# A change to a kernel

A Trainium2 kernel in Tile for eight cores. Each change is traced through the code before it is run; then its result is given, and at the end why.

## The inputs

From the reference program:

~~~python
kernel_name = 'mk_recurrent_d1_jaxref_r4_aa4fe6'
_drawn_inputs = setup_float32
def setup_float32(seed: int=0):
    np.random.seed(seed)
    _w = jnp.asarray
    def _L0_attn_setup():
        import jax, jax.numpy as jnp
        import numpy as np
        D_MODEL = 512
        N_HEADS = 16
        SEQ_LEN = 512
        BATCH = 2
        BIAS_MAX = 8.0
        def alibi_bias(n_heads, seq_len, dtype):
            pos = jnp.arange(1 - seq_len, 1, dtype=dtype)
            m = jnp.arange(1, n_heads + 1, dtype=dtype) * (BIAS_MAX / n_heads)
            slopes = 1.0 / 2.0 ** m
            return pos[None, :] * slopes[:, None]
        key = jax.random.key(0)
        k1, k2, k3 = jax.random.split(key, 3)
        s = 1.0 / np.sqrt(D_MODEL)
        x = jax.random.normal(k1, (BATCH, SEQ_LEN, D_MODEL), dtype=jnp.float32)
        Wqkv = jax.random.normal(k2, (3 * D_MODEL, D_MODEL), dtype=jnp.float32) * s
        b_qkv = jnp.zeros((3 * D_MODEL,), dtype=jnp.float32)
        Wout = jax.random.normal(k3, (D_MODEL, D_MODEL), dtype=jnp.float32) * s
        b_out = jnp.zeros((D_MODEL,), dtype=jnp.float32)
        return {'x': x, 'Wqkv': Wqkv, 'b_qkv': b_qkv, 'Wout': Wout, 'b_out': b_out}
    _L0_attn_in = _L0_attn_setup()
    def _L0_ffn_setup():
        import jax, jax.numpy as jnp
        import numpy as np
        DIM = 512
        HIDDEN = 2048
        NUM_EXPERTS = 2
        BATCH, SEQ = (4, 256)
        key = jax.random.key(0)
        k1, k2, k3, k4 = jax.random.split(key, 4)
        x = jax.random.normal(k1, (BATCH, SEQ, DIM), dtype=jnp.float32)
        w_router = jax.random.normal(k2, (NUM_EXPERTS, DIM), dtype=jnp.float32) * (1.0 / np.sqrt(DIM))
        w_fc = jax.random.normal(k3, (NUM_EXPERTS, HIDDEN, DIM), dtype=jnp.float32) * (1.0 / np.sqrt(DIM))
        w_proj = jax.random.normal(k4, (NUM_EXPERTS, DIM, HIDDEN), dtype=jnp.float32) * (1.0 / np.sqrt(HIDDEN))
        return {'x': x, 'w_router': w_router, 'w_fc': w_fc, 'w_proj': w_proj}
    _L0_ffn_in = _L0_ffn_setup()
    _d = {'L0_attn_x': _L0_attn_in['x'], 'L0_attn_Wqkv': _L0_attn_in['Wqkv'], 'L0_attn_b_qkv': _L0_attn_in['b_qkv'], 'L0_attn_Wout': _L0_attn_in['Wout'], 'L0_attn_b_out': _L0_attn_in['b_out'], 'L0_ffn_w_router': _L0_ffn_in['w_router'], 'L0_ffn_w_fc': _L0_ffn_in['w_fc'], 'L0_ffn_w_proj': _L0_ffn_in['w_proj']}
    _x0 = _d['L0_attn_x']
    _d['L0_attn_x'] = jax.random.normal(jax.random.fold_in(jax.random.key(0), 1), (8, 512, 512), dtype=_x0.dtype)
    del _x0
    return _d
def setup_float32(seed=0):
    import zlib
    import numpy as np
    out = dict(_drawn_inputs(seed))
    spreads = {'L0_attn_b_qkv': (0.0, 0.1), 'L0_attn_b_out': (0.0, 0.1)}
    factors = {}
    for name, (base, spread) in spreads.items():
        noise = np.random.default_rng([zlib.crc32(name.encode()), seed]).standard_normal(out[name].shape)
        drawn = base * np.exp(spread * noise) if base else spread * noise
        out[name] = jnp.asarray(drawn.astype(out[name].dtype))
    for name, factor in factors.items():
        out[name] = (out[name] * factor).astype(out[name].dtype)
    return out
def setup_inputs():
    return {k: jnp.asarray(v).astype(jnp.bfloat16) for k, v in setup_float32(0).items()}
~~~

## The kernel

This version passes the check below.

~~~python
import numpy as np
import concourse.bass as bass
from concourse import mybir
from concourse.kernels.custom_comms.operand import get_peer_info
from concourse.libnrt import PhysicalAddress
from concourse.replica_groups import logical_to_physical_core_id
BF = mybir.dt.bfloat16
F32 = mybir.dt.float32
F16 = mybir.dt.float16
I32 = mybir.dt.int32
ACT = mybir.ActivationFunctionType
ALU = mybir.AluOpType
AX = mybir.AxisListType
ET = mybir.EngineType
H = 16
NS = 640
def input_shard_spec():
    return {"L0_attn_x": (("core_a", "core_b", "hbm"), None, None)}
def _qwidth(h):
    return 128 if h < 2 else 256 if h < 4 else 512
def _exp_pieces():
    cols, table = {}, []
    for h in range(H):
        slope = 2.0 ** (-(h + 1) * 0.5)
        R = _qwidth(h)
        for kt in range(4):
            for a in range(0, 512, R):
                if a + R <= 128 * kt:
                    continue
                cols[h, kt, a] = len(table)
                k = 128 * kt + np.arange(128)
                table.append(slope * (k - (a + R / 2)))
    return cols, np.stack(table, 1).astype(np.float32)
TBLK = {0: [0, 4], 1: [0, 1, 3, 4], 2: [0, 1, 2, 3, 4], 3: [0, 1, 2, 3, 4]}
def kernel(tc, ins, outs):
    nc = tc.nc
    x, wqkv, bqkv = ins["L0_attn_x"], ins["L0_attn_Wqkv"], ins["L0_attn_b_qkv"]
    wout, bout = ins["L0_attn_Wout"], ins["L0_attn_b_out"]
    wr, wfc, wproj = ins["L0_ffn_w_router"], ins["L0_ffn_w_fc"], ins["L0_ffn_w_proj"]
    out = outs[0]
    V, S, G, PE = nc.vector, nc.scalar, nc.gpsimd, nc.tensor
    ecols, etab = _exp_pieces()
    NE = etab.shape[1]
    p = np.arange(128)
    tok = p[:, None] + 128 * np.arange(4)[None, :]
    blk = p[:, None] + 128 * np.arange(5)[None, :]
    thr = np.tile(np.array([[128.0, 256.0, 384.0]]), (128, 1))
    f32c = np.concatenate([etab, 639.0 - tok, blk, thr], 1).astype(np.float32)
    f16c = np.concatenate([np.eye(128), (p[:, None] < p[None, :])], 1).astype(np.float16)
    f32d = nc.inline_tensor(f32c, name="f32c")
    f16d = nc.inline_tensor(f16c, name="f16c")
    from contextlib import ExitStack
    with ExitStack() as st:
        cst = st.enter_context(tc.sbuf_pool(name="cst", bufs=1))
        wrk = st.enter_context(tc.sbuf_pool(name="wrk", bufs=2))
        psum = st.enter_context(tc.psum_pool(name="psum", bufs=1))
        def ps(tag, bufs, dtype=F32, shape=(128, 512)):
            return psum.tile(list(shape), dtype, name=tag, tag=tag, bufs=bufs)
        x_sb = cst.tile([128, 4, 512], BF, name="x_sb")
        for t in range(4):
            (nc.sync if t % 2 == 0 else S).dma_start(out=x_sb[:, t, :], in_=x[0, t * 128 : (t + 1) * 128, :])
        fc = cst.tile([128, f32c.shape[1]], F32, name="fc")
        hc = cst.tile([128, f16c.shape[1]], F16, name="hc")
        bqk = cst.tile([8, 128], BF, name="bqk")
        wr2 = cst.tile([2, 512], BF, name="wr2")
        brow = cst.tile([1, 1024], BF, name="brow")
        idb = cst.tile([128, 128], BF, name="idb")
        pm = cst.tile([2, 128], BF, name="pm")
        ones16 = cst.tile([128, 128], F16, name="ones16")
        onesb = cst.tile([128, 128], BF, name="onesb")
        zrow = cst.tile([128, 512], BF, name="zrow")
        sched = tc.manual_schedule(engines={ET.PE, ET.Pool, ET.SP})
        sched.__enter__()
        G.dma_start(out=wr2[:], in_=wr[:, :])
        G.dma_start(out=bqk[:], in_=bqkv[0:1024].rearrange("(t p) -> t p", p=128))
        G.memset(pm[:], 1.0)
        G.affine_select(out=pm[:], in_=pm[:], pattern=[[0, 128]], compare_op=ALU.is_ge, fill=-1.0, base=0, channel_multiplier=-1)
        G.memset(idb[:], 1.0)
        G.affine_select(out=idb[:], in_=idb[:], pattern=[[1, 128]], compare_op=ALU.is_equal, fill=0.0, base=0, channel_multiplier=-1)
        G.dma_start(out=brow[:, 0:512], in_=bqkv[1024:1536].unsqueeze(0))
        G.dma_start(out=hc[:], in_=f16d[:, :])
        G.dma_start(out=fc[:], in_=f32d[:, :])
        G.dma_start(out=brow[:, 512:1024], in_=bout[:].unsqueeze(0))
        G.memset(onesb[:], 1.0)
        G.memset(ones16[:], 1.0)
        G.memset(zrow[:], 0.0)
        ebias = fc[:, 0:NE]
        c639 = fc[:, NE : NE + 4]
        cblk = fc[:, NE + 4 : NE + 9]
        cthr = fc[:, NE + 9 : NE + 12]
        id16 = hc[:, 0:128]
        tri16 = hc[:, 128:256]
        epst = cst.tile([128, 1], F32, name="epst")
        V.memset(epst[:], 1e-5)
        warm = cst.tile([128, 512], BF, name="warm")
        V.memset(warm[:], 0.0)
        wact = cst.tile([128, 1], F32, name="wact")
        S.activation(out=wact[:], in_=epst[:], func=ACT.Sqrt)
        woT = cst.tile([128, 4, 512], BF, name="woT")
        wfT = cst.tile([128, 2 * 4 * 2048], BF, name="wfT")
        wpT = cst.tile([128, 2 * 16 * 512], BF, name="wpT")
        xs = cst.tile([128, 4, NS], BF, name="xs")
        qT = [cst.tile([128, 512], BF, name=f"qT{g}") for g in range(4)]
        kT = [cst.tile([128, 512], BF, name=f"kT{g}") for g in range(4)]
        v_sb = cst.tile([128, 4, 512], BF, name="v_sb")
        s_sb = cst.tile([128, 4, 512], BF, name="s_sb")
        ctxT = [cst.tile([128, 512], BF, name=f"ctxT{g}") for g in range(4)]
        ppT = [cst.tile([128, 512], BF, name=f"ppT{b}") for b in range(5)]
        hw = cst.tile([128, 4], F32, name="hw")
        early = late = cst
        dpool = st.enter_context(tc.tile_pool(name="dram", bufs=1, space=bass.MemoryType.DRAM))
        xs_d = dpool.tile([NS, 512], BF, name="xs_d")
        r0 = cst.tile([128, 4096], BF, name="r0", tag="r0")
        r1 = cst.tile([128, 4096], BF, name="r1", tag="r1")
        wqT = [v.rearrange("p (k n) -> p k n", k=4) for v in (r0[:, 0:2048], r0[:, 2048:4096], r1[:, 0:2048])]
        xnTa = r1[:, 2048:4096].rearrange("p (k n) -> p k n", k=4)
        for i, a, b in ((0, 128, 256), (1, 128, 256), (2, 0, 512), (0, 256, 512), (1, 256, 512), (0, 0, 128), (1, 0, 128)):
            nc.sync.dma_start_transpose(out=wqT[i][:, :, a:b], in_=wqkv[i * 512 + a : i * 512 + b, :])
        wf4 = wfT[:].rearrange("p (e k n) -> p e k n", e=2, k=4)
        wp4 = wpT[:].rearrange("p (e j n) -> p e j n", e=2, j=16)
        def load_fc(e):
            for q in range(4):
                r = slice(q * 512, q * 512 + 512)
                nc.sync.dma_start_transpose(out=wf4[:, e, :, r], in_=wfc[e, r, :])
        def load_proj(e, qs=(0, 1, 2, 3)):
            for q in qs:
                r = slice(q * 512, q * 512 + 512)
                nc.sync.dma_start_transpose(out=wp4[:, e, q * 4 : q * 4 + 4, :], in_=wproj[e, :, r])
        load_fc(0)
        xn = early.tile([128, 4, 512], BF, name="xn")
        mv = early.tile([128, 4, 2], F32, name="mv")
        rstd = early.tile([128, 4], F32, name="rstd")
        for i in range(9):
            w = ps("av", 2)
            PE.matmul(w[:], lhsT=warm[:, 0:128], rhs=warm[:], start=True, stop=True)
        wdp = ps("s", 4)
        PE.matmul(wdp[:], lhsT=pm[:], rhs=wr2[:], start=True, stop=True)
        wd = wdp[:]
        bvb = cst.tile([128, 512], BF, name="bvb")
        bob = cst.tile([128, 512], BF, name="bob")
        bqkT = cst.tile([128, 8], F32, name="bqkT")
        def bn(t):
            st6 = wrk.tile([128, 6], F32, name="st6")
            V.bn_stats(out=st6[:], in_=x_sb[:, t, :])
            V.bn_aggr(out=mv[:, t, :], in_=st6[:])
            S.activation(out=rstd[:, t : t + 1], in_=mv[:, t, 1:2], func=ACT.Sqrt, bias=epst[:])
        tps = {}
        def norm(t):
            V.reciprocal(out=rstd[:, t : t + 1], in_=rstd[:, t : t + 1])
            V.tensor_scalar(
                out=xn[:, t, :], in0=x_sb[:, t, :], scalar1=mv[:, t, 0:1], scalar2=rstd[:, t : t + 1],
                op0=ALU.subtract, op1=ALU.mult,
            )
            tps[t] = tp = ps("hp", 2, BF)
            for k in range(4):
                PE.transpose(tp[:, k * 128 : (k + 1) * 128], xn[:, t, k * 128 : (k + 1) * 128], idb[:])
            for i in range(2):
                w = ps("av", 2)
                PE.matmul(w[:], lhsT=warm[:, 0:128], rhs=warm[:], start=True, stop=True)
        def tcopy(t):
            S.copy(out=xnTa[:, :, t * 128 : (t + 1) * 128], in_=tps[t][:].rearrange("p (k q) -> p k q", k=4))
        dl = early.tile([128, 4], F32, name="dl")
        e0 = early.tile([128, 4], F16, name="e0")
        ne0 = early.tile([128, 4], F32, name="ne0")
        sc = early.tile([128, 5], F32, name="sc")
        sci = early.tile([128, 5], I32, name="sci")
        eoi = cst.tile([128, 3], I32, name="eoi")
        sc16 = early.tile([128, 4], F16, name="sc16")
        with tc.manual_schedule(engines={ET.DVE, ET.Activation}):
            bn(0)
            bn(1)
            norm(0)
            bn(2)
            tcopy(0)
            norm(1)
            bn(3)
            tcopy(1)
            norm(2)
            tcopy(2)
            norm(3)
            tcopy(3)
            for t in range(4):
                junk = wrk.tile([128, 512], F32, name="th")
                V.scalar_tensor_tensor(
                    out=junk[:], in0=x_sb[:, t, :], scalar=mv[:, t, 0:1], in1=wd[:], op0=ALU.subtract, op1=ALU.mult,
                    accum_out=dl[:, t : t + 1],
                )
            S.activation(out=wact[:], in_=rstd[:, 3:4], func=ACT.Exp)
            V.tensor_tensor(out=dl[:], in0=dl[:], in1=rstd[:], op=ALU.mult)
            V.tensor_scalar(out=e0[:], in0=dl[:], scalar1=0.0, scalar2=None, op0=ALU.is_ge)
            V.tensor_scalar(out=ne0[:], in0=dl[:], scalar1=0.0, scalar2=None, op0=ALU.is_lt)
            V.tensor_tensor(out=sc[:, 0:4], in0=ne0[:], in1=c639, op=ALU.mult)
        bps = ps("av", 2, BF)
        PE.transpose(bps[:, 0:8], bqk[:], idb[0:8, 0:8])
        V.tensor_copy(out=bqkT[:], in_=bps[:, 0:8])
        bb = ps("av", 2)
        PE.matmul(bb[:], lhsT=onesb[0:1, :], rhs=brow[:, 0:512], start=True, stop=True)
        S.copy(out=bvb[:], in_=bb[:])
        def val(t):
            a = ps("av", 2)
            for k in range(4):
                PE.matmul(a[:], lhsT=xnTa[:, k, t * 128 : (t + 1) * 128], rhs=wqT[2][:, k, :], start=k == 0, stop=k == 3)
            V.tensor_tensor(out=v_sb[:, t, :], in0=a[:], in1=bvb[:], op=ALU.add)
        def qk(g, parts=(0, 1)):
            for which in parts:
                dst = (qT, kT)[which]
                a = ps("hp", 2)
                o = g * 128
                for k in range(4):
                    PE.matmul(a[:], lhsT=wqT[which][:, k, o : o + 128], rhs=xnTa[:, k, :], start=k == 0, stop=k == 3)
                bc = bqkT[:, which * 4 + g : which * 4 + g + 1]
                V.tensor_scalar(out=dst[g][:], in0=a[:], scalar1=bc, scalar2=None, op0=ALU.add)
        scale = 32.0 ** -0.5
        pts = {}
        later = []
        def do_later(n):
            for f, c in later[:n]:
                f(c)
            del later[:n]
        pending = []
        def flush():
            while pending:
                pt = pending.pop()
                G.affine_select(
                    out=pt[:, :, 0:128], in_=pt[:, :, 0:128], pattern=[[0, 4], [1, 128]], compare_op=ALU.is_ge, fill=0.0,
                    base=0, channel_multiplier=-1,
                )
        def scores(g, kt):
            flush()
            q0 = 128 * kt
            pt = late.tile([128, 4, 512 - q0], BF, name=f"pt{kt}", bufs=2)
            sps = [ps("s", 4) for i in range(4)]
            for i in range(4):
                r = slice(32 * i, 32 * i + 32)
                PE.matmul(sps[i][:, q0:512], lhsT=kT[g][r, q0 : q0 + 128], rhs=qT[g][r, q0:512], start=True, stop=True)
            for i in range(4):
                h = 4 * g + i
                R = _qwidth(h)
                for a in range(0, 512, R):
                    lo, hi = max(a, q0), a + R
                    if hi <= lo:
                        continue
                    c = ecols[h, kt, a]
                    S.activation(
                        out=pt[:, i, lo - q0 : hi - q0], in_=sps[i][:, lo:hi], func=ACT.Exp, bias=ebias[:, c : c + 1], scale=scale
                    )
            pending.append(pt)
            pts[g, kt] = pt
        def av(g):
            flush()
            cp = ps("av", 2)
            dp = ps("av", 2)
            for kt in range(4):
                for i in range(4):
                    r = slice(32 * i, 32 * i + 32)
                    PE.matmul(dp[r, 128 * kt : 512], lhsT=onesb[:, 0:32], rhs=pts[g, kt][:, i, :], start=kt == 0, stop=kt == 3, tile_position=(0, 32 * i))
            for kt in range(4):
                for i in range(4):
                    h = 4 * g + i
                    r = slice(32 * i, 32 * i + 32)
                    PE.matmul(cp[r, 128 * kt : 512], lhsT=v_sb[:, kt, h * 32 : h * 32 + 32], rhs=pts[g, kt][:, i, :], start=kt == 0, stop=kt == 3, tile_position=(0, 32 * i))
            dsb = wrk.tile([128, 512], F32, name="dsb")
            csb = wrk.tile([128, 512], F32, name="csb")
            S.copy(out=dsb[:], in_=dp[:])
            S.copy(out=csb[:], in_=cp[:])
            def piece(c):
                r = slice(c * 128, c * 128 + 128)
                V.reciprocal(out=dsb[:, r], in_=dsb[:, r])
                G.tensor_tensor(out=ctxT[g][:, r], in0=csb[:, r], in1=dsb[:, r], op=ALU.mult)
            later.extend((piece, c) for c in range(4))
        def outproj(t):
            a = ps("s", 4)
            for g in range(4):
                PE.matmul(a[:], lhsT=ctxT[g][:, t * 128 : (t + 1) * 128], rhs=woT[:, g, :], start=g == 0, stop=g == 3)
            V.tensor_tensor(out=s_sb[:, t, :], in0=a[:], in1=bob[:], op=ALU.add)
            V.tensor_scalar(out=s_sb[:, t, :], in0=s_sb[:, t, :], scalar1=hw[:, t : t + 1], scalar2=None, op0=ALU.mult)
        def slots():
            rp = ps("av", 2)
            for t in range(4):
                for tt in range(t + 1):
                    PE.matmul(
                        rp[:, t : t + 1], lhsT=tri16 if tt == t else ones16[:], rhs=e0[:, tt : tt + 1], start=tt == 0, stop=tt == t
                    )
            for tt in range(4):
                PE.matmul(rp[:, 4:5], lhsT=ones16[:], rhs=e0[:, tt : tt + 1], start=tt == 0, stop=tt == 3)
            V.tensor_tensor(out=sc[:, 0:4], in0=sc[:, 0:4], in1=rp[:, 0:4], op=ALU.add)
            V.tensor_tensor(out=sc[:, 4:5], in0=cblk[:, 0:1], in1=rp[:, 4:5], op=ALU.add)
            V.tensor_copy(out=sci[:], in_=sc[:])
            eo = early.tile([128, 3], F32, name="eo")
            V.tensor_scalar(out=eo[:], in0=cthr, scalar1=rp[:, 4:5], scalar2=8192.0, op0=ALU.is_ge, op1=ALU.mult)
            V.tensor_copy(out=eoi[:], in_=eo[:])
            V.tensor_copy(out=sc16[:], in_=sc[:, 0:4])
            scat = []
            for t in range(5):
                scat.append(G.indirect_dma_start(
                    out=xs_d[:, :], out_offset=bass.IndirectOffsetOnAxis(ap=sci[:, t : t + 1], axis=0),
                    in_=xn[:, t, :] if t < 4 else zrow[:], in_offset=None,
                ))
            for i in range(5):
                for j in range(i):
                    tc.declare_no_dep(scat[i].ins, scat[j].ins, reason="every slot is written once")
        with tc.manual_schedule(engines={ET.DVE}):
            qk(1, (0,))
            slots()
            qk(1, (1,))
        val(0)
        scores(1, 0)
        val(1)
        val(2)
        scores(1, 1)
        qk(2)
        scores(1, 2)
        val(3)
        scores(1, 3)
        qk(3)
        scores(2, 0)
        qk(0)
        av(1)
        scores(2, 1)
        load_proj(0, (0,))
        nc.sync.dma_start_transpose(out=xs[:, :, :], in_=xs_d[:, :])
        load_proj(0, (1, 2, 3))
        load_fc(1)
        load_proj(1)
        nc.sync.dma_start_transpose(out=woT[:, :, :], in_=wout[:, :])
        scb = early.tile([128, 4, 128], F16, name="scb")
        G.tensor_copy(out=scb[:], in_=sc16[:].unsqueeze(2).to_broadcast([128, 4, 128]))
        def unpermuter():
            ab = early.tile([128, 4], F32, name="ab")
            V.tensor_scalar(out=ab[:], in0=dl[:], scalar1=-1.0, scalar2=None, op0=ALU.mult)
            V.tensor_tensor(out=ab[:], in0=ab[:], in1=dl[:], op=ALU.min)
            S.activation(out=ab[:], in_=ab[:], func=ACT.Exp)
            V.tensor_scalar(out=ab[:], in0=ab[:], scalar1=2.0, scalar2=2.0, op0=ALU.mult, op1=ALU.add)
            V.reciprocal(out=hw[:], in_=ab[:])
            bb = ps("av", 2)
            PE.matmul(bb[:], lhsT=onesb[0:1, :], rhs=brow[:, 512:1024], start=True, stop=True)
            S.copy(out=bob[:], in_=bb[:])
            srp = ps("av", 2)
            for t in range(4):
                PE.matmul(srp[:, t * 128 : (t + 1) * 128], lhsT=scb[:, t, :], rhs=id16, start=True, stop=True)
            srow = early.tile([128, 512], F16, name="srow")
            V.tensor_copy(out=srow[:], in_=srp[:])
            for b in range(5):
                V.tensor_scalar(out=ppT[b][:], in0=srow[:], scalar1=cblk[:, b : b + 1], scalar2=None, op0=ALU.is_equal)
        big = cst
        recv = []
        for i in range(4):
            rt = cst.tile([128, 4096 if i < 2 else 3584], BF, name=f"r{i}", tag=f"r{i}")[:, 0:3584]
            recv.append(rt.rearrange("p (r d) -> p r d", r=7) if i < 2 else rt.rearrange("p (r t d) -> p r t d", r=7, t=2))
        eoff = {0: 0, 4: 8192}
        for i, b in enumerate((1, 2, 3)):
            eoff[b] = nc.values_load(
                eoi[0:1, i : i + 1], engines=[ET.PE], min_val=0, max_val=8192,
                skip_runtime_bounds_check_because="a comparison result times 8192",
            )
        ysb, asb, yps = {}, {}, {}
        for b in range(5):
            ysb[b] = late.tile([128, 512], BF, name=f"y{b}")
        def fcg(b, jg):
            if jg == 0:
                asb[b] = late.tile([128, 16, 128], BF, name="a_sb", bufs=2)
            hp = ps("hp", 2)
            for jj in range(4):
                j = jg * 4 + jj
                for k in range(4):
                    PE.matmul(
                        hp[:, jj * 128 : (jj + 1) * 128], lhsT=wfT[:, bass.ds(eoff[b] + (k * 2048 + j * 128), 128)],
                        rhs=xs[:, k, b * 128 : (b + 1) * 128], start=k == 0, stop=k == 3,
                    )
            hv = hp[:].rearrange("p (j q) -> p j q", j=4)
            lr = wrk.tile([128, 4, 128], BF, name="lr")
            lm = wrk.tile([128, 4, 128], BF, name="lm")
            if b in (2, 3) or jg % 2:
                S.activation(out=lr[:], in_=hv, func=ACT.Abs, scale=0.5)
            else:
                V.tensor_scalar(out=lr[:], in0=hv, scalar1=0.5, scalar2=None, op0=ALU.mult)
            V.tensor_tensor(out=lm[:], in0=hv, in1=lr[:], op=ALU.max)
            G.tensor_tensor(out=asb[b][:, jg * 4 : jg * 4 + 4, :], in0=lm[:], in1=lm[:], op=ALU.mult)
        def proj(b, j0, j1, c0=0, c1=512):
            if j0 == 0:
                yps[b, c0] = ps("av", 2)
            yp = yps[b, c0]
            do_later(2)
            for j in range(j0, j1):
                PE.matmul(yp[:, 0 : c1 - c0], lhsT=asb[b][:, j, :], rhs=wpT[:, bass.ds(eoff[b] + (j * 512 + c0), c1 - c0)], start=j == 0, stop=j == 15)
            if j1 == 16:
                if c0 == 256:
                    S.copy(out=ysb[b][:, c0:c1], in_=yp[:, 0 : c1 - c0])
                else:
                    V.tensor_copy(out=ysb[b][:, c0:c1], in_=yp[:, 0 : c1 - c0])
        ot = {}
        def gate(gp, t, c0, c1, o):
            n = c1 - c0
            th = wrk.tile([128, 512], F32, name="th")
            S.activation(out=th[:, 0:n], in_=gp[:, c0:c1], func=ACT.Tanh, scale=hw[:, t : t + 1])
            u = wrk.tile([128, 512], BF, name="u")
            V.scalar_tensor_tensor(out=u[:, 0:n], in0=th[:, 0:n], scalar=1.0, in1=gp[:, c0:c1], op0=ALU.add, op1=ALU.mult)
            V.tensor_tensor(out=u[:, 0:n], in0=u[:, 0:n], in1=s_sb[:, t, c0:c1], op=ALU.mult)
            V.tensor_tensor(out=o, in0=u[:, 0:n], in1=x_sb[:, t, c0:c1], op=ALU.add)
        def unperm(gp, t, blocks, first, last, c0=0, c1=512):
            for n, b in enumerate(blocks):
                PE.matmul(
                    gp[:, c0:c1], lhsT=ppT[b][:, t * 128 : (t + 1) * 128], rhs=ysb[b][:, c0:c1],
                    start=first and n == 0, stop=last and n == len(blocks) - 1,
                )
        def combine(t):
            gp = ps("s", 4)
            unperm(gp, t, TBLK[t], True, True)
            ot[t] = late.tile([128, 512], BF, name=f"o{t}")
            gate(gp, t, 0, 512, ot[t][:])
        dsched = tc.manual_schedule(engines={ET.DVE})
        dsched.__enter__()
        fcg(0, 0)
        fcg(0, 1)
        scores(2, 2)
        fcg(0, 2)
        fcg(0, 3)
        scores(2, 3)
        proj(0, 0, 8)
        scores(3, 0)
        proj(0, 8, 16)
        fcg(4, 0)
        scores(3, 1)
        fcg(4, 1)
        av(2)
        scores(3, 2)
        fcg(4, 2)
        fcg(4, 3)
        unpermuter()
        scores(3, 3)
        proj(4, 0, 8)
        scores(0, 0)
        proj(4, 8, 16)
        fcg(1, 0)
        scores(0, 1)
        av(3)
        fcg(1, 1)
        fcg(1, 2)
        scores(0, 2)
        fcg(1, 3)
        proj(1, 0, 8)
        scores(0, 3)
        proj(1, 8, 16)
        flush()
        fcg(3, 0)
        fcg(3, 1)
        av(0)
        pid = nc.sync.partition_id()
        with tc.collective(replica_groups=[list(range(8))], shared_outs=recv, sems=4) as cc:
            def send(i):
                for arm in tc.SwitchCoreId([ET.Pool], n=128):
                    rank = arm.logical % 8
                    base = arm.logical - rank
                    if rank == 0:
                        total = 0
                        for r in range(1, 8):
                            src = PhysicalAddress.from_phys(logical_to_physical_core_id(base + r, arm.node_id_4), node_id=arm.node_id_4)
                            total += bin(get_peer_info(src, arm.pa).peer_dma_mask).count("1")
                        cc.wait_entry_barrier(synchronizes=[recv[i]])
                        cc.wait_inc(cc.sems[i], total, acquire=[recv[i]])
                    else:
                        dst = PhysicalAddress.from_phys(logical_to_physical_core_id(base, arm.node_id_4), node_id=arm.node_id_4)
                        pi = get_peer_info(arm.pa, dst)
                        cc.remote_dma(
                            recv[i][:, rank - 1], ot[i][:], remote_sem=cc.sems[i], pid=pi.peer_pid,
                            routing_id=pi.peer_routing_id, dma_engine_mask=pi.peer_dma_mask,
                        )
            def store(i):
                with tc.If(pid == 0):
                    if i < 2:
                        ts = slice(i * 128, (i + 1) * 128)
                        nc.sync.dma_start(out=out[0, ts, :], in_=ot[i][:])
                        nc.sync.dma_start(out=out[1:8, ts, :].rearrange("r p d -> p r d"), in_=recv[i])
                    else:
                        cs = slice(256 * (i - 2), 256 * (i - 1))
                        nc.sync.dma_start(out=out[0, 256:512, cs].rearrange("(t p) d -> p t d", p=128), in_=ot[i][:])
                        for t in (2, 3):
                            nc.sync.dma_start(out=out[1:8, t * 128 : t * 128 + 128, cs].rearrange("r p d -> p r d"), in_=recv[i][:, :, t - 2, :])
            fcg(3, 2)
            do_later(1)
            fcg(3, 3)
            do_later(1)
            fcg(2, 0)
            do_later(1)
            fcg(2, 1)
            do_later(1)
            proj(3, 0, 16)
            outproj(0)
            outproj(1)
            combine(0)
            fcg(2, 2)
            outproj(2)
            fcg(2, 3)
            send(0)
            outproj(3)
            combine(1)
            store(0)
            send(1)
            gp = {(t, c0): ps("s", 4) for c0 in (0, 256) for t in (2, 3)}
            for c0 in (0, 256):
                for t in (2, 3):
                    unperm(gp[t, c0], t, (0, 1, 3, 4), True, False, c0, c0 + 256)
            store(1)
            for i, c0, c1 in ((2, 0, 256), (3, 256, 512)):
                ot[i] = late.tile([128, 2, 256], BF, name=f"o{i}")
            def last(i, c0, c1):
                for t in (2, 3):
                    unperm(gp[t, c0], t, (2,), False, True, c0, c1)
                    gate(gp[t, c0], t, c0, c1, ot[i][:, t - 2, :])
            proj(2, 0, 16, 0, 256)
            proj(2, 0, 8, 256, 512)
            last(2, 0, 256)
            send(2)
            proj(2, 8, 16, 256, 512)
            last(3, 256, 512)
            send(3)
            store(2)
            store(3)
        dsched.__exit__(None, None, None)
        sched.__exit__(None, None, None)
~~~

## The check

Each version is built for the chip and then run in the instruction-level simulator with its race detector on. The run must end, and the outputs must be finite and agree with the reference within bounds. A version can fail by a data race, a semaphore race, a deadlock, NaN or inf, wrong values, a read of memory that it has not written, or a refusal by the build. The simulator fills memory that was never written with NaN and refuses most reads of bytes that still belong to an earlier tile. Tile gives a tile its slot at its first write; tiles of one tag take their slots in the order in which the code first writes them, while other ready work may be reordered; a deadlock over slots is found when the kernel is built.

## Change 1, to the kernel above

~~~diff
--- before.py
+++ after.py
@@ -45,7 +45,8 @@
     tok = p[:, None] + 128 * np.arange(4)[None, :]
     blk = p[:, None] + 128 * np.arange(5)[None, :]
     thr = np.tile(np.array([[128.0, 256.0, 384.0]]), (128, 1))
-    f32c = np.concatenate([etab, 639.0 - tok, blk, thr], 1).astype(np.float32)
+    slopes = np.tile((2.0 ** (-0.5 * np.arange(1, 17)))[None, :], (128, 1))
+    f32c = np.concatenate([etab, 639.0 - tok, blk, thr, slopes, tok], 1).astype(np.float32)
     f16c = np.concatenate([np.eye(128), (p[:, None] < p[None, :])], 1).astype(np.float16)
     f32d = nc.inline_tensor(f32c, name="f32c")
     f16d = nc.inline_tensor(f16c, name="f16c")
@@ -88,6 +89,8 @@
         c639 = fc[:, NE : NE + 4]
         cblk = fc[:, NE + 4 : NE + 9]
         cthr = fc[:, NE + 9 : NE + 12]
+        cslope = fc[:, NE + 12 : NE + 28]
+        cqpos = fc[:, NE + 28 : NE + 32]
         id16 = hc[:, 0:128]
         tri16 = hc[:, 128:256]
         epst = cst.tile([128, 1], F32, name="epst")
@@ -100,11 +103,14 @@
         wfT = cst.tile([128, 2 * 4 * 2048], BF, name="wfT")
         wpT = cst.tile([128, 2 * 16 * 512], BF, name="wpT")
         xs = cst.tile([128, 4, NS], BF, name="xs")
-        qT = [cst.tile([128, 512], BF, name=f"qT{g}") for g in range(4)]
-        kT = [cst.tile([128, 512], BF, name=f"kT{g}") for g in range(4)]
+        qT_all = cst.tile([128, 2048], BF, name="qT")
+        kT_all = cst.tile([128, 2048], BF, name="kT")
+        qT = [qT_all[:, g * 512 : g * 512 + 512] for g in range(4)]
+        kT = [kT_all[:, g * 512 : g * 512 + 512] for g in range(4)]
         v_sb = cst.tile([128, 4, 512], BF, name="v_sb")
         s_sb = cst.tile([128, 4, 512], BF, name="s_sb")
-        ctxT = [cst.tile([128, 512], BF, name=f"ctxT{g}") for g in range(4)]
+        ctxT_all = cst.tile([128, 2048], BF, name="ctxT")
+        ctxT = [ctxT_all[:, g * 512 : g * 512 + 512] for g in range(4)]
         ppT = [cst.tile([128, 512], BF, name=f"ppT{b}") for b in range(5)]
         hw = cst.tile([128, 4], F32, name="hw")
         early = late = cst
@@ -209,8 +215,9 @@
                 for k in range(4):
                     PE.matmul(a[:], lhsT=wqT[which][:, k, o : o + 128], rhs=xnTa[:, k, :], start=k == 0, stop=k == 3)
                 bc = bqkT[:, which * 4 + g : which * 4 + g + 1]
-                V.tensor_scalar(out=dst[g][:], in0=a[:], scalar1=bc, scalar2=None, op0=ALU.add)
+                V.tensor_scalar(out=dst[g], in0=a[:], scalar1=bc, scalar2=None, op0=ALU.add)
         scale = 32.0 ** -0.5
+        fsum = cst.tile([128, 8], F32, name="fsum")
         pts = {}
         later = []
         def do_later(n):
@@ -261,13 +268,58 @@
                     PE.matmul(cp[r, 128 * kt : 512], lhsT=v_sb[:, kt, h * 32 : h * 32 + 32], rhs=pts[g, kt][:, i, :], start=kt == 0, stop=kt == 3, tile_position=(0, 32 * i))
             dsb = wrk.tile([128, 512], F32, name="dsb")
             csb = wrk.tile([128, 512], F32, name="csb")
-            S.copy(out=dsb[:], in_=dp[:])
+            S.activation(out=dsb[:], in_=dp[:], func=ACT.Copy, accum_out=fsum[:, g : g + 1])
             S.copy(out=csb[:], in_=cp[:])
             def piece(c):
                 r = slice(c * 128, c * 128 + 128)
                 V.reciprocal(out=dsb[:, r], in_=dsb[:, r])
                 G.tensor_tensor(out=ctxT[g][:, r], in0=csb[:, r], in1=dsb[:, r], op=ALU.mult)
+            def total(c):
+                junk = wrk.tile([128, 512], F32, name="csb")
+                S.activation(out=junk[:], in_=dsb[:], func=ACT.Copy, accum_out=fsum[:, 4 + g : 5 + g])
             later.extend((piece, c) for c in range(4))
+            later.append((total, 0))
+        def exact_attention():
+            iok = wrk.tile([128, 512], F32, name="th")
+            G.iota(iok[:], pattern=[[1, 512]], base=0, channel_multiplier=0, allow_small_or_imprecise_dtypes=True)
+            with tc.For_i(0, 4, 1) as g:
+                kst = wrk.tile([128, 512], BF, name="lr", tag="lr")
+                V.tensor_copy(out=kst[:], in_=kT_all[:, bass.ds(g * 512, 512)])
+                vst = wrk.tile([128, 4, 128], BF, name="lm", tag="lm")
+                V.tensor_copy(out=vst[:], in_=v_sb[:, :, bass.ds(g * 128, 128)])
+                slp = wrk.tile([128, 4], F32, name="slp")
+                V.tensor_copy(out=slp[:], in_=cslope[:, bass.ds(g * 4, 4)])
+                for qt in range(4):
+                    qst = wrk.tile([128, 128], BF, name="qst")
+                    V.tensor_copy(out=qst[:], in_=qT_all[:, bass.ds(g * 512 + qt * 128, 128)])
+                    cp = ps("av", 2)
+                    for i in range(4):
+                        r = slice(32 * i, 32 * i + 32)
+                        sp = ps("s", 4)
+                        PE.matmul(sp[:], lhsT=qst[r, :], rhs=kst[r, :], start=True, stop=True)
+                        bt = wrk.tile([128, 512], F32, name="dsb")
+                        V.tensor_scalar(out=bt[:], in0=iok[:], scalar1=cqpos[:, qt : qt + 1], scalar2=-1e30, op0=ALU.is_gt, op1=ALU.mult)
+                        V.scalar_tensor_tensor(out=bt[:], in0=iok[:], scalar=slp[:, i : i + 1], in1=bt[:], op0=ALU.mult, op1=ALU.add)
+                        V.scalar_tensor_tensor(out=bt[:], in0=sp[:], scalar=scale, in1=bt[:], op0=ALU.mult, op1=ALU.add)
+                        nm = wrk.tile([128, 1], F32, name="nm")
+                        V.tensor_reduce(out=nm[:], in_=bt[:], axis=AX.X, op=ALU.max)
+                        V.tensor_scalar(out=nm[:], in0=nm[:], scalar1=-1.0, scalar2=None, op0=ALU.mult)
+                        den = wrk.tile([128, 1], F32, name="den")
+                        S.activation(out=bt[:], in_=bt[:], func=ACT.Exp, bias=nm[:], accum_out=den[:])
+                        V.reciprocal(out=den[:], in_=den[:])
+                        pn = wrk.tile([128, 512], BF, name="u")
+                        V.tensor_scalar(out=pn[:], in0=bt[:], scalar1=den[:], scalar2=None, op0=ALU.mult)
+                        tp = ps("hp", 2, BF)
+                        for kt in range(4):
+                            PE.transpose(tp[:, kt * 128 : kt * 128 + 128], pn[:, kt * 128 : kt * 128 + 128], idb[:])
+                        pT = wrk.tile([128, 512], BF, name="pT")
+                        S.copy(out=pT[:], in_=tp[:])
+                        for kt in range(4):
+                            PE.matmul(
+                                cp[r, 0:128], lhsT=vst[:, kt, r], rhs=pT[:, kt * 128 : kt * 128 + 128],
+                                start=kt == 0, stop=kt == 3, tile_position=(0, 32 * i),
+                            )
+                    V.tensor_copy(out=ctxT_all[:, bass.ds(g * 512 + qt * 128, 128)], in_=cp[:, 0:128])
         def outproj(t):
             a = ps("s", 4)
             for g in range(4):
@@ -483,8 +535,23 @@
             fcg(2, 0)
             do_later(1)
             fcg(2, 1)
-            do_later(1)
-            proj(3, 0, 16)
+            do_later(2)
+            proj(3, 0, 8)
+            fok = cst.tile([128, 8], F32, name="fok")
+            fcnt = cst.tile([128, 1], F32, name="fcnt")
+            V.tensor_scalar(out=fok[:], in0=fsum[:], scalar1=1e25, scalar2=0.0, op0=ALU.is_lt, op1=ALU.add, accum_out=fcnt[:])
+            fc16 = cst.tile([128, 1], F16, name="fc16")
+            V.tensor_copy(out=fc16[:], in_=fcnt[:])
+            fp = ps("s", 4)
+            PE.matmul(fp[:, 0:1], lhsT=ones16[:], rhs=fc16[:], start=True, stop=True)
+            flag = cst.tile([128, 1], I32, name="flag")
+            V.tensor_copy(out=flag[:], in_=fp[:, 0:1])
+            proj(3, 8, 16)
+            good = nc.values_load(
+                flag[0:1, 0:1], min_val=0, max_val=1024, skip_runtime_bounds_check_because="a count of at most 1024",
+            )
+            with tc.If(good < 1025):
+                exact_attention()
             outproj(0)
             outproj(1)
             combine(0)
~~~

### Trace

1. The hunks, in order.
 - Constants: `f32c` grows by 16 slope columns and 4 position columns. `cslope` and `cqpos` are views of `fc`.
 - `qT`, `kT` and `ctxT` become slices of three [128, 2048] BF tiles of the same total size.
 - `qk` writes `dst[g]` directly, and `fsum` [128, 8] F32 is new.
 - `av`: the copy of `dp` gains `accum_out=fsum[:, g : g + 1]`. A fifth deferred item, `total`, writes `fsum[:, 4 + g : 5 + g]` with a scratch of tag `csb`.
 - `exact_attention`: a `For_i` loop over g. It uses PSUM tags `s`, `av` and `hp`, and SBUF tags `th`, `lr`, `lm`, `dsb`, `u`, `slp`, `qst`, `nm`, `den` and `pT`.
 - Tail: `do_later(1)` becomes `do_later(2)` and `proj(3, 0, 16)` is split at 8. Between the halves stand `fok`, `fcnt`, `fc16`, `fp` and `flag`. Afterwards come a register load and an `If`.

2. Constant columns. NE is 20 for heads 0 and 1 (10 each), plus 12 for heads 2 and 3 (6 each), plus 48 for the other twelve heads: 80. The old width is 80+4+5+3 = 92. `cslope` covers 92:108 and `cqpos` 108:112, which matches the concatenation order `slopes, tok` and the new width 112. `G.dma_start(out=fc[:], in_=f32d[:, :])` writes all of it. This closes.

3. Space. The per-partition sum, small tiles rounded to 32 bytes:
 - `x_sb` through `wact`, with the wider `fc`: 11520.
 - `woT`, `wfT`, `wpT`, `xs`: 4096 + 65536 + 5120 = 74752.
 - q, k, v, s and ctx: 20480; `ppT` 5120; `hw` 32; `r0` and `r1` 16384; `xn` 4096.
 - Statistics, bias and small routing tiles: 2400.
 - `pt0` to `pt3`, two each: 20480.
 - `scb`, `ab`, `srow`: 2080; `r2` and `r3` 14336; `y` 5120; `a_sb` 8192; the `o` tiles 4096.
 - Old `wrk`: 2 × 9248 = 18496.

 These make 207584. The new `wrk` tags add 2 × (32+256+32+32+1024) = 2752, and the five new `cst` tiles add 160. The total is 210496 against about 208 KiB, about 212,800. The Trainium skill's SBUF page calls 208 KiB approximate, so the margin of about 2,300 bytes is thin, but the printed sum fits.

4. The deferred queue. Each `av` now appends five items, p0 to p3 and then `total`, while most drains are unchanged. By hand:
 - `av(1)`: 5. `proj(0,0,8)` leaves 3 and `proj(0,8,16)` leaves 1, namely total1.
 - `av(2)`: 6. `proj(4,0,8)` takes total1 and p0, leaving 4. `proj(4,8,16)` leaves 2: p3 and total2.
 - `av(3)`: 7. `proj(1,0,8)` takes p3 and total2, leaving 5. `proj(1,8,16)` leaves 3: p2, p3 and total3.
 - `av(0)`: 8, with total0 last.
 - `do_later(1)` after `fcg(3, 2)`: 7; after `fcg(3, 3)`: 6; after `fcg(2, 0)`: 5.
 - `do_later(2)` after `fcg(2, 1)`: 3, that is p2, p3 and total0 of group 0.
 - `proj(3, 0, 8)` calls `do_later(2)` once: 1 remains.

 The remaining item is `total` for g = 0, which writes `fsum[:, 4:5]`.

5. Who writes `fsum` before its first whole read? Columns 0 to 3 are written by the four `av` calls. Columns 5, 6 and 7 come from total1, total2 and total3, drained in step 4. The next traced line is `V.tensor_scalar(out=fok[:], in0=fsum[:], scalar1=1e25, ...)`, which reads all eight columns. Column 4 has no writer yet: `fsum` has no memset, and total0 is emitted only by the `do_later(2)` inside the later `proj(3, 8, 16)`. Could the free order of ScalarE put that write first? No: in trace order the later write follows the read, so the recorded dependency makes total0 wait for the read. The read of column 4 on all 128 partitions therefore precedes its write on every schedule.

6. What does that read do? The slot belongs to `fsum`, since other columns are written, so this is a read of unwritten bytes in a live tile. Those bytes hold NaN in the simulator. If the comparison is false for NaN, it gives 0, the count stays finite and `good < 1025` holds regardless. The numbers alone could therefore survive, but the check names a read of unwritten memory as a failure in itself.

7. Slots of `dsb` and `csb` with the delayed queue. At `av(3)`, the `dsb` of group 1 has finished because total1 ran in `proj(4, 0, 8)`. At `av(0)`, that of group 2 has finished because total2 ran in `proj(1, 0, 8)`. For `csb`, total1's scratch takes group 1's slot after its pieces. `av(3)` can take the finished scratch slot while group 2's p3 is pending. Total2's scratch takes group 2's slot, and `av(0)` again finds a finished scratch. No cycle over these slots appears.

8. The added branch. The count is at most 128 × 8 = 1024, so `good < 1025` is always true and the exact path always runs.
 - Scores: `qst[r, :]` by `kst[r, :]` gives [128 q, 512 k], with each row tile in its own `s` tile, which satisfies the PSUM page's rule about different row tiles.
 - Mask: `iok > cqpos` marks k > q, with q = p + 128·qt. The bias slope·k differs from the reference by a constant per row, which softmax removes.
 - At g = 0, g = 2 and g = 3 the slices start at 0, 1024 and 1536 for q, k and ctx, and at 0, 256 and 384 for v. All stay inside their tiles.
 - Four transposes fill `pT` as [k, q]. `vst[:, kt, r]` by `pT` accumulates over kt into quadrant i of `cp`. The PSUM page states that groups in different quadrants of one bank are independent.
 - `iok` is written by GpSimd in SBUF, and no GpSimd operand is in PSUM.

 The arithmetic closes. The printed lines do not settle how a loop nested in `If` is built under the manual schedules.

9. The flag path: `fcnt` is at most 8, exact in F16. The ones matmul gives at most 1024, and `flag` is written before the register load. This closes apart from the input of step 5.

10. Weighing. The certain fault is the off-by-one drain: eight items wait after `av(0)`, seven are drained before `fok`, and `fsum[:, 4:5]` is read unwritten. It comes before the branch executes. The thin space margin and the nested control flow are lesser, unproven risks. NaN as the reported form is the nearest alternative, and a pass is possible only if the comparison hides the NaN and the read goes unreported. The forecast is a failure by reading memory that was never written.

Verdict before the run: it reads memory that it has not written, or goes out of bounds (chance of passing: 12 in 100).

### Result

The version read memory that it had not written, or went out of bounds.

~~~text
concourse.bass_interp.WorkerFailure: Worker process crashed during simulation: 1 (exit code 1), 2 (exit code 1), 3 (exit code 1), 4 (exit code 1), 5 (exit code 1), 6 (exit code 1), 7 (exit code 1), 8 (exit code 1)
Worker 1 raised RuntimeError: Attempt to read data for sbuf tensor fsum_291 (id: 58) accessed memory that's partially uninitialized
(The other workers' errors are in this exception's `raised`, and on stderr.)
~~~

## Trying a fix

Steps 4 and 5 found it: the message's partially uninitialized `fsum_291` is `fsum`, whose column 4 awaits `total` for group 0 when `fok` reads all eight. One more drained item is needed before `fok`; the existing `do_later` beside it supplies that.

~~~diff
--- before.py
+++ after.py
@@ -536,5 +536,5 @@
             do_later(1)
             fcg(2, 1)
-            do_later(2)
+            do_later(3)
             proj(3, 0, 8)
             fok = cst.tile([128, 8], F32, name="fok")
~~~

Eight items wait after `av(0)`; three single drains, `do_later(3)` and the drain in `proj(3, 0, 8)` now empty the queue, so `fsum[:, 4:5]` is written before `fok` reads it. No tile is added. The main risk is what the stop hid: `good < 1025` always enters the `For_i` loop of `exact_attention`, which has not yet been shown to run cleanly. Its arithmetic closes, which makes a pass somewhat likelier than not. Chance of passing: 66 in 100.

The patched version passed the check.

The run confirms that column 4 of `fsum` now has its writer before the `fok` read, and that the code the stop hid, `exact_attention` included, passes the check; the patched version was not run on a chip. The patch cures the fault: it supplies the missing sum and gives up no part of the change, emitting the last deferred items only slightly earlier. Raising one of the three preceding `do_later(1)` calls by one would give the same count (not run).

## Why change 1 failed

The rule comes from the check: bytes must be written before they are read. An item in `later` records no write until it is drained, so Tile cannot order that write ahead of a read already traced.

Before the change there was no `fsum`. Each `av` deferred four items, and after `av(0)` exactly four waited. The four `do_later(1)` calls emptied the queue, so every piece of `ctxT` was written before `outproj(0)`.

On a chip (not run) the outputs should not change. Each comparison contributes 0 or 1, so the count is at most 1024 whatever the stale bytes hold. `good < 1025` is then always true, and `exact_attention` always runs. Only the checker objects here, though a threshold that could fail would make the stale column matter.

The trace in hindsight. The trace's forecast was right. Steps 4 and 5 decided it, and the recount of the queue gives the same numbers. The sum of 210496 bytes also recounts. The result settles step 6: the partial read is reported even though the comparison could have hidden the value. Step 8 left the loop nested in the `If` open, and step 3 the thin margin of about 2,300 bytes. The patched version keeps both and passed, which settles them for the build and the simulator only.

To carry over. When a change adds items to a deferred queue and a later whole-tile read depends on them, count appended against drained items up to that read, and match every column to a writer emitted before it.
